# A change to a kernel

A Trainium2 kernel in raw Bass. Each change is traced through the code before it is run; then its result is given, and at the end why.

## The inputs

From the reference program:

~~~python
kernel_name = 'mk_metaformer_d1_conv_nchw128_348d61'
_drawn_inputs = setup_inputs
def setup_inputs(seed: int = 0):
    np.random.seed(seed)
    _w = jnp.asarray
    def _rec_inputs():
        import jax
        import jax.numpy as jnp
        _gk = jax.random.key(seed)
        x = -0.000125 + 0.9999 * jax.random.normal(jax.random.fold_in(_gk, 1), (16, 128, 128, 128), jnp.float32)
        return x
    x = _rec_inputs()
    def _L0_conv_setup():
        import jax, jax.numpy as jnp
        import numpy as np
        HEADS = 4
        DIM_HEAD = 32
        DIM = 128
        HIDDEN = HEADS * DIM_HEAD
        key = jax.random.key(seed)
        k1, k2, k3, k4 = jax.random.split(key, 4)
        b, c, h, w = (16, DIM, 128, 128)
        x = jax.random.normal(k1, (b, c, h, w), dtype=jnp.float32)
        w_qkv = jax.random.normal(k2, (HIDDEN * 3, DIM), dtype=jnp.float32) * (1.0 / np.sqrt(DIM))
        w_out = jax.random.normal(k3, (DIM, HIDDEN), dtype=jnp.float32) * (1.0 / np.sqrt(HIDDEN))
        b_out = jax.random.normal(k4, (DIM,), dtype=jnp.float32) * 0.01
        g = jnp.ones((DIM,), dtype=jnp.float32)
        return {'x': x, 'w_qkv': w_qkv, 'w_out': w_out, 'b_out': b_out, 'g': g}
    _L0_conv_all = _L0_conv_setup()
    _L0_conv_in = {k: v for k, v in _L0_conv_all.items() if k in ('w_qkv', 'w_out', 'b_out', 'g', )}
    del _L0_conv_all
    def _L0_ffn_setup():
        import jax, jax.numpy as jnp
        import numpy as np
        BN_EPS = 1e-05
        key = jax.random.key(seed)
        k1, k2, k3 = jax.random.split(key, 3)
        B, T, I, H = (64, 2048, 128, 128)
        x = jax.random.normal(k1, (B, T, I), dtype=jnp.float32)
        W = jax.random.normal(k2, (H, I), dtype=jnp.float32) * (1.0 / np.sqrt(I))
        V = jnp.linalg.qr(jax.random.normal(k3, (H, H), dtype=jnp.float32))[0]
        gamma = jnp.ones((H,), dtype=jnp.float32)
        beta = jnp.zeros((H,), dtype=jnp.float32)
        return {'x': x, 'W': W, 'V': V, 'gamma': gamma, 'beta': beta}
    _L0_ffn_all = _L0_ffn_setup()
    _L0_ffn_in = {k: v for k, v in _L0_ffn_all.items() if k in ('W', 'V', 'gamma', 'beta', )}
    del _L0_ffn_all
    return {
        "x": x,
        "L0_conv_w_qkv": _L0_conv_in["w_qkv"],
        "L0_conv_w_out": _L0_conv_in["w_out"],
        "L0_conv_b_out": _L0_conv_in["b_out"],
        "L0_conv_g": _L0_conv_in["g"],
        "L0_ffn_W": _L0_ffn_in["W"],
        "L0_ffn_V": _L0_ffn_in["V"],
        "L0_ffn_gamma": _L0_ffn_in["gamma"],
        "L0_ffn_beta": _L0_ffn_in["beta"],
    }
def setup_inputs(seed=0):
    import zlib
    import numpy as np
    out = dict(_drawn_inputs(seed))
    spreads = {'L0_conv_g': (1.0, 0.2), 'L0_ffn_gamma': (1.0, 0.6), 'L0_ffn_beta': (0.0, 0.556)}
    factors = {'L0_conv_w_qkv': 8.0, 'L0_conv_w_out': 8.0}
    for name, (base, spread) in spreads.items():
        noise = np.random.default_rng([zlib.crc32(name.encode()), seed]).standard_normal(out[name].shape)
        drawn = base * np.exp(spread * noise) if base else spread * noise
        out[name] = jnp.asarray(drawn.astype(out[name].dtype))
    for name, factor in factors.items():
        out[name] = (out[name] * factor).astype(out[name].dtype)
    return out
~~~

## The kernel

This version passes the check below. Parts that the changes do not touch are left out, as marked.

~~~python
import numpy as np
import concourse.bass as bass
from concourse import mybir
from contextlib import ExitStack
F32 = mybir.dt.float32
I32 = mybir.dt.int32
ALU = mybir.AluOpType
ACT = mybir.ActivationFunctionType
AX = mybir.AxisListType.X
C = 128
HEADS = 4
DH = C // HEADS
CH = 512
TL = CH // 128
SEG = 1024
SG = 4
ST = CH // SG
# ... lines 18 to 27 left out
def build(nc, x, w_qkv, w_out, b_out, g, W, V, gamma, beta, out):
    B, _, N = x.shape
    NC = N // CH
    J = N // SEG
    NB = SEG // T
    COLS = B * J
    CC = COLS // 2
    XP = 1
    IPM = SEG // ST
    TOK = B * N
    assert J % SG == 0 and IPM % 4 == 0 and ST % T == 0 and SG % XP == 0 and NB % 2 == 0 and CC * GS <= 512
    assert WARM <= NG // 2
    assert B % 2 == 0 and ST == 2 * T and NB % 4 == 0
    assert WARM % 2 == 0 and CC % Q == 0 and CC == C and C == 4 * Q and XP == 1
# ... lines 42 to 47 stand in the diff
            return ctx.enter_context(nc.semaphore(name))
        def sb(name, shape, dt=F32, stack=ctx):
            return stack.enter_context(nc.sbuf_tensor(name, shape, dt))
        bank = [ctx.enter_context(nc.psum_tensor(f"bank{i}", [C, 512], F32)) for i in range(8)]
        ident = sb("ident", [C, C])
        VT = sb("VT", [C, C])
        WzT = sb("WzT", [C, C])
        zbias = sb("zbias", [C, 1])
        r_all = sb("r_all", [C, TOK // C])
        r_t = [sb(f"r_t{p}", [C, COLS // Q, T]) for p in range(2)]
        y = [sb(f"y{c}", [C, RING, GS, CC]) for c in range(2)]
        y_start = [sb(f"y_start{c}", [C, CC]) for c in range(2)]
        n_sweeps = sb("n_sweeps", [1, 1], I32)
        w_in, ident_ok = sem("w_in"), sem("ident_ok")
# ... lines 62 to 71 stand in the diff
            sem(s) for s in ("img_init", "img_rz", "gs_sb", "gT_ps", "gT_sb", "ctx_ps", "ctx_sb", "m_ps", "m_sb"))
        x2_in = [sem(f"x2_in{i}") for i in range(4)]
        q_in = [sem(f"q_in{i}") for i in range(4)]
        o_ps, o_sq, o_sum, o_var, o_rstd, o_nrm, on_ps, x1_sb, x1T_ps, s_bn, s_mv, s_var, s_rstd, gram_ps, s_kept, thT_sb = (
            sem(s) for s in ("o_ps", "o_sq", "o_sum", "o_var", "o_rstd", "o_nrm", "on_ps", "x1_sb", "x1T_ps", "s_bn", "s_mv", "s_var",
                             "s_rstd", "gram_ps", "s_kept", "thT_sb"))
        W_mid, qkv_mid = sem("W_mid"), sem("qkv_mid")
        x1_st = [sem(f"x1_st{i}") for i in range(4)]
        r_perm, rT_ps, rT_sb, r_st = (sem(s) for s in ("r_perm", "rT_ps", "rT_sb", "r_st"))
        bn_c, bn_ps, bn_var, bn_veps, bn_rstd, bn_w, bn_wps, bn_done = (
            sem(s) for s in ("bn_c", "bn_ps", "bn_var", "bn_veps", "bn_rstd", "bn_w", "bn_wps", "bn_done"))
        settled = {e.engine: sem(f"settled_{n}") for n, e in (("sp", nc.sync), ("pool", nc.gpsimd), ("dve", nc.vector))}
        r_in = [sem(f"r_in{p}") for p in range(2)]
        x1_in = [[sem(f"x1_in{c}{p}") for p in range(2)] for c in range(2)]
        out_st = [[sem(f"out_st{c}{p}") for p in range(2)] for c in range(2)]
        start_ok = [sem(f"start_ok{c}") for c in range(2)]
        r_wide = [sem(f"r_wide{c}") for c in range(2)]
        th_ok = [sem(f"th_ok{c}") for c in range(2)]
        z_done = [sem(f"z_done{c}") for c in range(2)]
        pre_ps = [sem(f"pre_ps{c}") for c in range(2)]
        y_sb = [sem(f"y_sb{c}") for c in range(2)]
        slot_free = [sem(f"slot_free{c}") for c in range(2)]
        a = ExitStack()
        def sa(name, shape, dt=F32):
            return sb(name, shape, dt, a)
# ... lines 97 to 103 left out
        WoT = sa("WoT", [C, C])
        bias_rows = sa("bias_rows", [C, C])
        WT = sa("WT", [C, C])
        head_mask = sa("head_mask", [C, C])
        tmp = sa("tmp", [C, C])
        small = sa("small", [C, 16])
        cert_row = sa("cert_row", [1, 4])
        minus_half = sa("minus_half", [C, TL])
        veps = sa("veps", [C, 3, TL])
        zeros = sa("zeros", [C, 2 * (C + 1)])
        rP = sa("rP", [C, 2, IPM, CC])
        rT = sa("rT", [C, 2, SEG])
        cov = sa("cov", [C, C + 1])
        Wz = sa("Wz", [C, C])
# ... lines 118 to 127 stand in the diff
        alpha = sa("alpha", [C, 4])
        Gs = sa("Gs", [C, C])
        GT = sa("GT", [C, C])
        ctxT = sa("ctxT", [C, C])
        MT = sa("MT", [C, C])
        ek = sa("ek", [C, 2, CH])
        ekT = sa("ekT", [C, 2, CH])
        q_mx = sa("q_mx", [C, TL * HEADS])
        qs = sa("qs", [C, 4, CH])
        q_sum = sa("q_sum", [C, TL * HEADS])
        q_inv = sa("q_inv", [C, 2, TL * HEADS])
        qhT = sa("qhT", [C, 2, CH])
        q_image = sa("q_image", [C, N])
        x2in = sa("x2in", [C, 4, CH])
        qin = sa("qin", [C, 4, CH])
        sq = sa("sq", [C, 2, CH])
        ssq = sa("ssq", [C, 2, TL])
        orstd = sa("orstd", [C, 2, TL])
        onT = sa("onT", [C, 2, CH])
        s6 = sa("s6", [C, TL, 6])
        smv = sa("smv", [C, 2, TL, 2])
        srstd = sa("srstd", [C, 2, TL])
        thT = sa("thT", [C, 2, TL, C + 1])
# ... lines 151 to 157 stand in the diff
        class Step:
            def __init__(self, b, s, k=None, last=B):
                self.b, self.s, self.k, self.last = b, s, k, last
            def has(self, lag):
                if not isinstance(self.b, int):
                    assert 2 * NC + self.s >= lag
                    return True
                n, end = self.b * NC + self.s - lag, (B if lag < NC else self.last) * NC
                if self.k is not None:
                    assert (0 <= n) == (0 <= n + NC - 1 - self.s) and (n < end) == (n + NC - 1 - self.s < end)
                return 0 <= n < end
            def upto(self, lag):
                return self.b * NC + (0 if self.k is None else self.k * 4) + self.s - lag + 1
            def slot(self, lag, ring):
                return (self.s - lag) % ring
            def in_slot(self, lag, ring):
                return self.b * (NC // ring) + (0 if self.k is None else self.k * (4 // ring)) + (self.s - lag) // ring + 1
# ... lines 175 to 183 left out
            def has(self, lag):
                if self.k is not None:
                    assert lag <= self.s < self.s + NC - HEAD
                return 0 <= self.s - lag < NC
# ... lines 188 to 210 left out
        r_banks = [[bank[3], bank[4]], [bank[6], bank[7]]]
# ... lines 212 to 222 left out
        z_b = [[bank[1], bank[2]], [bank[3], bank[4]]]
        r_b = [[bank[5], bank[0]], [bank[6], bank[7]]]
# ... lines 225 to 233 left out
        def scan_dma(sp):
# ... lines 235 to 240 left out
            with sp.Fori(0, sweeps) as w:
                start, turns = w * SWEEP + WARM, w * (NB // 2)
                def loads_r(blk, p, used):
                    if used is not None:
                        for c in range(2):
                            sp.wait_ge(th_ok[c], used)
                            settle(sp)
                    load_r(blk, p)
                def reload(c, blk, p, stored):
                    sp.wait_ge(out_st[c][p], stored * 16 * (B // 2))
                    settle(sp)
                    load_x1(sp, c, blk, p)
                def store(c, p, until, lo, hi, n, between=None):
                    sp.wait_ge(slot_free[c], w * SWEEP + RING + until)
                    settle(sp)
# ... lines 256 to 289 left out
                for p in range(2):
                    sp.wait_ge(out_st[0][p], (turns + NB // 2) * 16 * (B // 2))
                    settle(sp)
                    sp.wait_ge(out_st[1][p], ((late_stored + NB // 2 + 1) if p == 0 else (turns + NB // 2)) * 16 * (B // 2))
                    settle(sp)
# ... lines 295 to 344 left out
        def scan_vector(dve):
            def block_steps(group, p, loaded, first, ahead, skip=0):
                n = NG - skip
                def widen(g, c):
# ... lines 349 to 353 left out
                    dve.transpose(r_b[c][g % 2][:], r_t[q][:, c * (CC // Q):(c + 1) * (CC // Q), h * GS:(h + 1) * GS]
                                  .rearrange("p i u -> p u i").unsqueeze(3).to_broadcast([C, GS, CC // Q, Q])).then_inc(r_wide[c], 1)
                def scale(g, c):
# ... lines 357 to 365 left out
                    dve.tensor_tensor(th_t[c][:, g % 2], x1_t[c][tile][:, :, h * GS:(h + 1) * GS].rearrange("p q u -> p u q"),
                                      r_b[c][g % 2][:].rearrange("p (u q) -> p u q", u=GS), ALU.mult).then_inc(th_ok[c], 1)
                def turn(g, c):
# ... lines 369 to 372 left out
                    scale(g, c)
# ... lines 374 to 417 left out
        def _(sp):
# ... lines 419 to 425 left out
            sp.dma_start(b_rows[:], b_out.partition_broadcast(C)).then_inc(w_in, 16)
# ... lines 427 to 429 left out
            def load_a1(b, c):
                sp.dma_start(xin[:, c % 4, :].rearrange("c (s n) -> c s n", n=ST), chunk(b, c)).then_inc(x_in[c % 4], 16)
            def load_x2(b, c):
                sp.dma_start(x2in[:, c % 4, :].rearrange("c (s n) -> c s n", n=ST), chunk(b, c)).then_inc(x2_in[c % 4], 16)
            def load_q(c):
                sp.dma_start(qin[:, c % 4, :], q_image[:, c * CH:(c + 1) * CH]).then_inc(q_in[c % 4], 16)
            def store_x1(half, b, c):
                cols = bass.ds(b * J + (SG * (c // IPM) - half * CC), SG)
                src = x1o[:, c % 4, :].rearrange("c (s n) -> c s n", n=ST)
                blk, done = c % IPM * 2, x1_st[c % 4]
                if half == 0:
                    for k in range(2):
                        sp.dma_start(x1_s[0][blk + k, :, cols, :], src[:, :, k * T:(k + 1) * T]).then_inc(done, 16)
                    sp.sem_inc(done, 16)
                else:
                    sp.dma_start(x1_s[1][blk, :, cols, T // 2:T], src[:, :, 0:T // 2]).then_inc(done, 16)
                    sp.dma_start(x1_s[1][blk + 1, :, cols, :], src[:, :, T // 2:T // 2 + T]).then_inc(done, 16)
                    sp.dma_start(x1_s[1][(blk + 2) % NB, :, cols, 0:T // 2], src[:, :, T // 2 + T:ST]).then_inc(done, 16)
            def of(b, s):
                return (b + s // NC, s % NC)
# ... lines 450 to 458 stand in the diff
                        if S.has(A2):
# ... lines 460 to 471 stand in the diff
            with sp.Fori(2, B // 2 + 1) as b:
                image(b, NC, (0, 0))
            image(B // 2 + 1, NC, (0, 1))
            with sp.Fori(B // 2 + 2, B - 1) as b:
                image(b, NC, (1, 1))
            image(B - 1, NC, (1, 1))
            image(B, NC, (1, 1))
            image(B + 1, TAIL, (1, 1))
            for u in range(4):
                sp.wait_ge(x1_st[u], B * (NC // 4) * 48)
            sp.wait_ge(gram_ps, B * NC)
            load_x1(sp, 0, NB - 1, 1)
            load_x1(sp, 1, 0, 0)
# ... lines 485 to 487 left out
        def _(pe):
# ... lines 489 to 492 left out
            for i, s in enumerate(srcs):
                pe.transpose(bank[1][:, i * C:(i + 1) * C], s, ident[:]).then_inc(wT_ps, 1)
            pe.wait_ge(W_mid, 1)
            for i, s in enumerate([W_in[:], V_in[:]]):
                pe.transpose(bank[2][:, i * C:(i + 1) * C], s, ident[:]).then_inc(wT_ps, 1)
            pe.wait_ge(wT_sb, 6)
            pe.matmul(bank[3][:, 0:C], VT[:], VT[:], start=True, stop=True).then_inc(wT_ps, 1)
            pe.wait_ge(cert, 1)
            pe.transpose(bank[3][0:1, C:2 * C], small[:, 0:1], ident[:]).then_inc(wT_ps, 1)
            pe.matmul(bank[0][:, 0:2 * (C + 1)], zeros[:, 0:C], zeros[:], start=True, stop=False, skip_group_check=True)
            pe.wait_ge(setup, 1)
            def tile(t):
                return slice(t * C, (t + 1) * C)
            def step(S):
                if S.has(0):
                    pe.wait_ge(x_in[S.slot(0, 4)], 16 * S.in_slot(0, 4))
                    if S.has(1):
                        pe.wait_ge(xT_sb, S.upto(1))
                    for t in range(TL):
                        i = pe.transpose(xT_b[:, tile(t)], xin[:, S.slot(0, 4), tile(t)], ident[:])
                    i.then_inc(xT_ps, 1)
                if S.has(A2):
                    pe.wait_ge(q_in[S.slot(A2, 4)], 16 * S.in_slot(A2, 4))
                    if S.at(D):
                        pe.wait_ge(m_sb, S.b)
                    if S.has(A2 + 1):
                        pe.wait_ge(o_nrm, S.upto(A2 + 1))
                    for t in range(TL):
                        i = pe.matmul(o_b[:, tile(t)], qin[:, S.slot(A2, 4), tile(t)], MT[:], start=True, stop=True)
                    i.then_inc(o_ps, 1)
                if S.has(A2 + 1):
                    pe.wait_ge(o_nrm, S.upto(A2 + 1))
                    if S.has(5):
                        pe.wait_ge(qh_sb, S.upto(5))
                    for t in range(TL):
                        i = pe.transpose(oq_b[:, tile(t)], onT[:, S.slot(A2 + 1, 2), tile(t)], ident[:])
# ... lines 529 to 545 stand in the diff
                    if S.has(3):
                        pe.wait_ge(ek_sb, S.upto(3))
                    pe.matmul(k_b[:], WkT[:], xh[:, S.slot(2, 2), :], start=True, stop=True).then_inc(k_ps, 1)
                    if S.has(3):
                        pe.wait_ge(q_sub, S.upto(3))
                    if S.at(4):
                        pe.wait_ge(gT_sb, S.b)
                    if S.at(5):
                        pe.wait_ge(ctx_sb, S.b)
                    if S.at(6):
                        pe.wait_ge(m_sb, S.b)
                    for t in range(TL):
                        i = pe.matmul(q_b[:, tile(t)], xh[:, S.slot(2, 2), tile(t)], WqT[:], start=True, stop=True)
                    i.then_inc(q_ps, 1)
                if S.has(4):
                    pe.wait_ge(q_nrm, S.upto(4))
                    if S.has(A2 + 1):
                        pe.wait_ge(x1_sb, S.upto(A2 + 1))
                    for t in range(TL):
                        i = pe.transpose(oq_b[:, tile(t)], qhT[:, S.slot(4, 2), tile(t)], ident[:])
                    i.then_inc(qh_ps, 1)
                if S.has(A2 + 2):
                    pe.wait_ge(x1_sb, S.upto(A2 + 2))
                    if S.has(A2 + 3):
                        pe.wait_ge(thT_sb, S.upto(A2 + 3))
                    for t in range(TL):
                        i = pe.transpose(x1T_b[:, tile(t)], x1o[:, S.slot(A2 + 2, 4), tile(t)], ident[:])
                    i.then_inc(x1T_ps, 1)
                if S.has(A2 + 4):
                    pe.wait_ge(thT_sb, S.upto(A2 + 4))
                    if S.has(3):
                        pe.wait_ge(g_res, S.upto(3))
                    if S.at(3):
                        pe.wait_ge(gs_sb, S.b)
                    for t in range(TL):
# ... lines 581 to 593 stand in the diff
                    if S.s == 3:
                        pe.wait_ge(gs_sb, S.b)
                        pe.transpose(q_b[:, 0:C], Gs[:], ident[:]).then_inc(gT_ps, 1)
                    elif S.s == 4:
                        pe.wait_ge(gT_sb, S.b)
                        pe.matmul(q_b[:, 0:C], WvT[:], GT[:], start=True, stop=True).then_inc(ctx_ps, 1)
                    else:
                        pe.wait_ge(ctx_sb, S.b)
                        pe.matmul(q_b[:, 0:C], ctxT[:], WoT[:], start=True, stop=True).then_inc(m_ps, 1)
            def tail(S):
                if S.has(0):
                    pe.wait_ge(q_in[S.slot(0, 4)], 16 * S.in_slot(0, 4))
                    if S.k is None and S.s < 2:
                        pe.wait_ge(m_sb, B)
                        pe.wait_ge(o_nrm, (B - 1) * NC)
                        pe.wait_ge(ek_sb, B * NC)
# ... lines 610 to 614 left out
                if S.has(2):
                    pe.wait_ge(o_nrm, S.upto(2))
                    pe.wait_ge(x1_sb, S.upto(3))
                    if S.k is None and S.s == 2:
                        pe.wait_ge(qh_sb, B * NC)
                    for t in range(TL):
                        i = pe.transpose(oq_b[:, tile(t)], onT[:, S.slot(2, 2), tile(t)], ident[:])
                    i.then_inc(on_ps, 1)
                if S.has(3):
# ... lines 624 to 628 left out
                    for t in range(TL):
                        i = pe.transpose(x1T_t[S.slot(3, 2)][:, tile(t)], x1o[:, S.slot(3, 4), tile(t)], ident[:])
# ... lines 631 to 638 left out
            for half in range(2):
                pe.wait_ge(r_perm, half + 1)
                for i in range(IPM):
                    t = pe.transpose(r_banks[half][i // 4][:, i % 4 * C:(i % 4 + 1) * C], rP[:, half, i, :], ident[:])
                    if i % 4 == 3:
                        t.then_inc(rT_ps, 1)
            pe.wait_ge(bn_c, 1)
            pe.matmul(bank[1][:, 0:C + 1], WT[:], cov[:], start=True, stop=True).then_inc(bn_ps, 1)
            pe.wait_ge(bn_w, 1)
            pe.transpose(bank[2][:, 0:C], Wz[:], ident[:]).then_inc(bn_wps, 1)
            pe.wait_ge(bn_done, 1)
            scan_tensor(pe)
        @block.scalar
        def _(act):
            act.wait_ge(wT_ps, 6)
            for i, d in enumerate([WqT[:], WkT[:], WvT[:], WoT[:]]):
                act.copy(d, bank[1][:, i * C:(i + 1) * C]).then_inc(wT_sb, 1)
# ... lines 656 to 666 stand in the diff
                if S.has(A2):
                    act.wait_ge(o_ps, S.upto(A2))
                    if S.has(A2 + 2):
                        act.wait_ge(o_sum, S.upto(A2 + 2))
                    act.activation(sq[:, S.slot(A2, 2), :], o_b[:], ACT.Square).then_inc(o_sq, 1)
                if S.has(3):
                    act.wait_ge(q_sub, S.upto(3))
                    act.activation(qs[:, S.slot(3, 4), :], qs[:, S.slot(3, 4), :], ACT.Exp).then_inc(q_exp, 1)
                if S.has(A2 + 3):
                    p = S.slot(A2 + 3, 2)
                    act.wait_ge(s_rstd, S.upto(A2 + 3))
                    if S.has(A2 + 5):
                        act.wait_ge(gram_ps, S.upto(A2 + 5))
                    for t in range(TL):
                        i = act.activation(thT[:, p, t, 0:C], x1T_b[:, t * C:(t + 1) * C], ACT.Copy, scale=srstd[:, p, t:t + 1])
# ... lines 682 to 695 stand in the diff
                    if S.has(A2 + 2):
                        act.wait_ge(on_ps, S.upto(A2 + 2))
                    for t in range(TL):
                        i = act.activation(onT[:, p, t * C:(t + 1) * C], o_b[:, t * C:(t + 1) * C], ACT.Copy,
                                           scale=orstd[:, p, t:t + 1])
                    i.then_inc(o_nrm, 1)
                if S.has(2):
                    act.wait_ge(k_max, S.upto(2))
                    if S.has(4):
                        act.wait_ge(ekT_ps, S.upto(4))
                    p = S.slot(2, 2)
                    act.activation(ek[:, p, :], k_b[:], ACT.Exp, bias=nmax[:, p:p + 1]).then_inc(ek_sb, 1)
                if S.has(4):
                    act.wait_ge(qh_ps, S.upto(4))
                    if S.has(4 + NC):
                        act.wait_ge(q_in[S.slot(4 + A2, 4)], 16 * S.in_slot(4 + NC, 4))
                    act.copy(q_image[:, bass.ds(S.in_image(4) * CH, CH)], oq_b[:]).then_inc(qh_sb, 1)
                if S.has(2):
                    if S.has(6):
                        act.wait_ge(g_res, S.upto(6))
                    a4, p = S.slot(2, 4), S.slot(2, 2)
                    act.activation(alpha[:, a4:a4 + 1], nmax[:, 1 - p:2 - p], ACT.Exp, bias=nmax[:, p:p + 1], scale=-1.0).then_inc(al_sb, 1)
            def tail(S):
                if S.has(5):
# ... lines 720 to 722 left out
                    for t in range(TL):
                        i = act.activation(thT[:, p, t, 0:C], x1T_t[p][:, t * C:(t + 1) * C], ACT.Copy, scale=srstd[:, p, t:t + 1])
# ... lines 725 to 730 left out
                if S.has(1):
# ... lines 732 to 734 left out
                    for t in range(TL):
                        i = act.activation(onT[:, p, t * C:(t + 1) * C], o_t[p][:, t * C:(t + 1) * C], ACT.Copy,
                                           scale=orstd[:, p, t:t + 1])
                    i.then_inc(o_nrm, 1)
            images(act, step, tail)
            for half in range(2):
                for i in range(2):
                    act.wait_ge(rT_ps, 2 * half + i + 1)
                    act.copy(rT[:, half, i * 512:(i + 1) * 512], r_banks[half][i][:]).then_inc(rT_sb, 1)
# ... lines 744 to 747 left out
        def _(pool):
            pool.memset(minus_half[:], -0.5)
            pool.memset(ident[:], 0.0).then_inc(setup_pool, 1)
            pool.wait_ge(setup_pool, 1)
            pool.affine_select(out=ident[:], in_=ident[:], compare_op=ALU.not_equal, fill=1.0, base=0,
                               pattern=[[-1, C]], channel_multiplier=1).then_inc(ident_ok, 1)
            def step(S):
                if S.has(A2 + 3):
                    p = S.slot(A2 + 3, 2)
                    pool.wait_ge(s_mv, S.upto(A2 + 3))
                    if S.has(A2 + 4):
                        pool.wait_ge(s_rstd, S.upto(A2 + 4))
                    settle(pool)
                    pool.tensor_scalar(veps[:, 2, :], smv[:, p, :, 1], 1e-5, None, ALU.add).then_inc(s_var, 1)
                    if S.has(A2 + 5):
                        pool.wait_ge(thT_sb, S.upto(A2 + 5))
# ... lines 764 to 769 stand in the diff
                        pool.wait_ge(qh_ps, S.upto(6))
                    pool.tensor_tensor(qhT[:, S.slot(4, 2), :].rearrange("q (h d) -> q h d", d=DH),
                                       qs[:, S.slot(4, 4), :].rearrange("q (h d) -> q h d", d=DH),
                                       q_inv[:, S.slot(4, 2), :].unsqueeze(2).to_broadcast([C, TL * HEADS, DH]),
                                       ALU.mult).then_inc(q_nrm, 1)
                if S.has(A2):
                    p = S.slot(A2, 2)
                    pool.wait_ge(o_sum, S.upto(A2))
                    if S.has(A2 + 1):
                        pool.wait_ge(o_rstd, S.upto(A2 + 1))
                    settle(pool)
                    pool.tensor_scalar(veps[:, 1, :], ssq[:, p, :], 1.0 / C, 1e-5, ALU.mult, ALU.add).then_inc(o_var, 1)
                    if S.has(A2 + 2):
# ... lines 783 to 796 stand in the diff
                if S.has(0):
                    p = S.slot(0, 2)
                    pool.wait_ge(x_mv, S.upto(0))
                    if S.has(1):
# ... lines 801 to 810 stand in the diff
                    pool.wait_ge(s_mv, S.upto(4))
                    pool.wait_ge(s_rstd, S.upto(5))
                    settle(pool)
                    pool.tensor_scalar(veps[:, 2, :], smv[:, p, :, 1], 1e-5, None, ALU.add).then_inc(s_var, 1)
                    pool.wait_ge(thT_sb, S.upto(6))
                    pool.wait_ge(s_kept, S.upto(6))
                    pool.wait_ge(s_var, S.upto(4))
                    pool.tensor_tensor(srstd[:, p, :], veps[:, 2, :], minus_half[:], ALU.pow).then_inc(s_rstd, 1)
                if S.has(0):
                    p = S.slot(0, 2)
                    pool.wait_ge(o_sum, S.upto(0))
                    pool.wait_ge(o_rstd, S.upto(1))
                    settle(pool)
                    pool.tensor_scalar(veps[:, 1, :], ssq[:, p, :], 1.0 / C, 1e-5, ALU.mult, ALU.add).then_inc(o_var, 1)
                    pool.wait_ge(o_nrm, S.upto(2))
                    pool.wait_ge(o_var, S.upto(0))
                    pool.tensor_tensor(orstd[:, p, :], veps[:, 1, :], minus_half[:], ALU.pow).then_inc(o_rstd, 1)
# ... lines 828 to 833 left out
            pool.wait_ge(bn_veps, 1)
            pool.tensor_tensor(small[:, 10:11], small[:, 13:14], minus_half[:, 0:1], ALU.pow).then_inc(bn_rstd, 1)
            pool.wait_ge(bn_done, 1)
            scan_pool(pool)
        @block.vector
        def _(dve):
            step_n = [0]
            def chain(ins):
                step_n[0] += 1
                ins.then_inc(dve_chain, 1)
                dve.wait_ge(dve_chain, step_n[0])
            chain(dve.memset(head_mask[:], 0.0))
            for h in range(HEADS):
# ... lines 847 to 854 stand in the diff
            dve.tensor_tensor(wqkv_in[:], wqkv_in[:], w_mean[:].unsqueeze(2).to_broadcast([C, 3, C]), ALU.subtract).then_inc(qkv_mid, 1)
            chain(dve.tensor_reduce(small[:, 3:4], b_rows[:], AX, ALU.add))
            chain(dve.tensor_scalar(small[:, 4:5], small[:, 3:4], 1.0 / C, None, ALU.mult))
            chain(dve.tensor_scalar(bias_rows[:], b_rows[:], small[:, 4:5], 1.0 / HEADS, ALU.subtract, ALU.mult))
            chain(dve.tensor_reduce(small[:, 14:15], W_in[:], AX, ALU.add))
            chain(dve.tensor_scalar(small[:, 15:16], small[:, 14:15], 1.0 / C, None, ALU.mult))
            dve.tensor_scalar(W_in[:], W_in[:], small[:, 15:16], None, ALU.subtract).then_inc(W_mid, 1)
            dve.wait_ge(W_mid, 1)
            dve.wait_ge(wT_sb, 6)
            chain(dve.tensor_reduce(small[:, 1:2], WoT[:], AX, ALU.add))
            chain(dve.tensor_scalar(small[:, 2:3], small[:, 1:2], 1.0 / C, None, ALU.mult))
            chain(dve.tensor_scalar(WoT[:], WoT[:], small[:, 2:3], None, ALU.subtract))
            dve.wait_ge(wT_ps, 7)
            dve.tensor_reduce(small[:, 0:1], bank[3][:, 0:C], AX, ALU.add, apply_absolute_value=True).then_inc(cert, 1)
            dve.wait_ge(wT_ps, 8)
            chain(dve.tensor_reduce(cert_row[:, 0:1], bank[3][0:1, C:2 * C], AX, ALU.max))
            chain(dve.tensor_scalar(cert_row[:, 1:2], cert_row[:, 0:1], CONTRACT, None, ALU.is_le))
            dve.tensor_scalar(n_sweeps[:], cert_row[:, 1:2], float(1 - J), float(J), ALU.mult, ALU.add).then_inc(setup, 1)
            def step(S):
                if S.has(0):
                    dve.wait_ge(xT_ps, S.upto(0))
                    if S.has(1):
                        dve.wait_ge(x_mv, S.upto(1))
                    for t in range(TL):
                        i = dve.bn_stats(bn6[:, t, :], xT_b[:, t * C:(t + 1) * C])
                    i.then_inc(x_bn, 1)
                if S.at(5):
                    dve.wait_ge(ctx_ps, S.b)
                    dve.tensor_tensor(ctxT[:], q_b[:, 0:C], head_mask[:], ALU.mult).then_inc(ctx_sb, 1)
# ... lines 884 to 888 left out
                if S.has(A2 + 1):
                    u = S.slot(A2 + 1, 4)
                    dve.wait_ge(on_ps, S.upto(A2 + 1))
                    dve.wait_ge(x2_in[u], 16 * S.in_slot(A2 + 1, 4))
                    if S.has(A2 + 5):
                        dve.wait_ge(x1T_ps, S.upto(A2 + 5))
                        dve.wait_ge(x1_st[u], 48 * S.in_slot(A2 + 5, 4))
                    dve.scalar_tensor_tensor(x1o[:, u, :], oq_b[:], cols_in[:, 2:3], x2in[:, u, :], ALU.mult, ALU.add).then_inc(x1_sb, 1)
# ... lines 897 to 902 left out
                if S.has(0):
                    p = S.slot(0, 2)
                    if S.has(2):
                        dve.wait_ge(x_var, S.upto(2))
                    dve.wait_ge(x_bn, S.upto(0))
                    settle(dve)
                    for t in range(TL):
                        i = dve.bn_aggr(mv[:, p, t, :], bn6[:, t, :])
                    i.then_inc(x_mv, 1)
                if S.at(3):
                    dve.wait_ge(g_ps, S.b * NC)
                    if S.has(A2 + 5):
                        dve.wait_ge(gram_ps, S.upto(A2 + 5))
# ... lines 916 to 921 stand in the diff
                        dve.wait_ge(g_ps, S.upto(4))
                    if S.has(A2 + 5):
                        dve.wait_ge(gram_ps, S.upto(A2 + 5))
                    if S.at(3):
                        dve.wait_ge(gs_sb, S.b)
                    a4 = S.slot(3, 4)
                    dve.tensor_scalar(G, G, alpha[:, a4:a4 + 1], None, ALU.mult).then_inc(g_res, 1)
                if S.has(2):
                    dve.wait_ge(k_ps, S.upto(2))
                    if S.has(3):
                        dve.wait_ge(k_max, S.upto(3))
                    dve.tensor_reduce(ncmax[:], k_b[:], AX, ALU.max, negate=True).then_inc(kc_max, 1)
                    dve.wait_ge(q_ps, S.upto(2))
# ... lines 935 to 939 left out
                    if S.has(3):
                        dve.wait_ge(al_sb, S.upto(3))
# ... lines 942 to 944 left out
                    dve.wait_ge(kc_max, S.upto(2))
                    dve.tensor_scalar(nmax[:, p:p + 1], ncmax[:], nmax[:, 1 - p:2 - p], None, ALU.min).then_inc(k_max, 1)
# ... lines 947 to 949 left out
                    dve.tensor_tensor(qs[:, S.slot(2, 4), :].rearrange("q (h d) -> q h d", d=DH), qv,
                                      q_mx[:].unsqueeze(2).to_broadcast([C, TL * HEADS, DH]), ALU.subtract).then_inc(q_sub, 1)
# ... lines 952 to 963 left out
                if S.has(A2 + 2):
# ... lines 965 to 968 left out
                    settle(dve)
# ... lines 970 to 972 left out
                if S.has(3):
# ... lines 974 to 976 left out
                    dve.reciprocal(q_inv[:, S.slot(3, 2), :], q_sum[:]).then_inc(q_rec, 1)
            def tail(S):
                if S.has(2):
                    u = S.slot(2, 4)
                    dve.wait_ge(on_ps, S.upto(2))
                    dve.wait_ge(x2_in[u], 16 * S.in_slot(2, 4))
                    dve.wait_ge(x1T_ps, S.upto(6))
                    dve.wait_ge(x1_st[u], 48 * S.in_slot(6, 4))
                    dve.scalar_tensor_tensor(x1o[:, u, :], oq_b[:], cols_in[:, 2:3], x2in[:, u, :], ALU.mult, ALU.add).then_inc(x1_sb, 1)
# ... lines 986 to 990 left out
                if S.has(3):
# ... lines 992 to 999 left out
                    settle(dve)
# ... lines 1001 to 1009 left out
            dve.tensor_scalar(cov[:], gram, 1.0 / TOK, None, ALU.mult).then_inc(bn_c, 1)
            dve.wait_ge(bn_ps, 1)
            chain(dve.tensor_tensor(tmp[:], bank[1][:, 0:C], W_in[:], ALU.mult))
            chain(dve.tensor_reduce(small[:, 6:7], tmp[:], AX, ALU.add))
            chain(dve.tensor_copy(small[:, 7:8], bank[1][:, C:C + 1]))
            chain(dve.tensor_tensor(small[:, 8:9], small[:, 7:8], small[:, 7:8], ALU.mult))
            dve.tensor_tensor(small[:, 9:10], small[:, 6:7], small[:, 8:9], ALU.subtract).then_inc(bn_var, 1)
            dve.wait_ge(bn_rstd, 1)
            chain(dve.tensor_tensor(small[:, 11:12], small[:, 10:11], cols_in[:, 0:1], ALU.mult))
            dve.tensor_scalar(Wz[:], W_in[:], small[:, 11:12], None, ALU.mult).then_inc(bn_w, 1)
            chain(dve.tensor_tensor(small[:, 12:13], small[:, 7:8], small[:, 11:12], ALU.mult))
            chain(dve.tensor_tensor(zbias[:], cols_in[:, 1:2], small[:, 12:13], ALU.subtract))
            dve.wait_ge(bn_wps, 1)
            dve.tensor_copy(WzT[:], bank[2][:, 0:C]).then_inc(bn_done, 1)
            scan_vector(dve)
_INS = ["x", "L0_conv_w_qkv", "L0_conv_w_out", "L0_conv_g", "L0_conv_b_out", "L0_ffn_W", "L0_ffn_V", "L0_ffn_gamma", "L0_ffn_beta"]
def program(nc, shapes):
    t = {n: nc.dram_tensor(f"in_{n}", s, F32, kind="ExternalInput").ap() for n, s in shapes.items()}
    out = nc.dram_tensor("out", shapes["x"], F32, kind="ExternalOutput").ap()
# ... lines 1029 to 1039 left out
~~~

## The check

Each version is built for the chip and then run in the instruction-level simulator with its race detector on. The run must end, and the outputs must be finite and agree with the reference within bounds. A version can fail by a data race, a semaphore race, a deadlock, NaN or inf, wrong values, a read of memory that it has not written, or a refusal by the build. The simulator fills memory that was never written with NaN and refuses most reads of bytes that still belong to an earlier tile. The race detector takes semaphore waits and drains, with what follows from them, as order. Queue order serves between TensorE's matmuls and transposes, except in the row-tile case below; on another engine it does not order a compute instruction's write after an earlier compute instruction's read, whatever the distance. It also counts as data races, when nothing orders them, two engines on one PSUM bank and 32-partition quadrant, reads included; two matmuls from different row tiles of one tiling mode into one bank and quadrant; and two Pool instructions in which different Q7 cores both read or both write the same 16 partitions, the cores being counted from each operand's start partition. A wait on an engine's compute instruction covers its earlier compute instructions. Most reads of SBUF or PSUM bytes last written under another tensor's name are refused, padding included.

## Change 1, to the kernel above

~~~diff
--- before.py
+++ after.py
@@ -42,6 +42,7 @@
     assert NC > FIRST + 8 and NC % 8 == 0 and B >= 4 and B % 2 == 0
     x1_s = [nc.dram_tensor(f"x1_scratch{c}", (NB, C, CC, T), F32).ap() for c in range(2)]
     r_s = nc.dram_tensor("r_scratch", (NB, Q, COLS // Q, T), F32).ap()
+    row_s = nc.dram_tensor("row_scratch", (2, CH), F32).ap()
     x_v = x.rearrange("b c (m s n) -> b c m s n", s=SG, n=SEG)
     with ExitStack() as ctx:
         def sem(name):
@@ -62,10 +63,12 @@
         wT_ps, cert = sem("wT_ps"), sem("cert")
         wT_sb, setup, setup_pool, dve_chain = (sem(s) for s in ("wT_sb", "setup", "setup_pool", "dve_chain"))
         x_in = [sem(f"x_in{i}") for i in range(4)]
-        xT_ps, x_bn, xT_sb, x_mv, x_var, x_rstd, ln = (
-            sem(s) for s in ("xT_ps", "x_bn", "xT_sb", "x_mv", "x_var", "x_rstd", "ln"))
-        xh_ps, xh_sb, k_ps, kc_max, k_max, al_sb, ek_sb, ekT_ps, ekT_sb, g_res, g_ps = (
-            sem(s) for s in ("xh_ps", "xh_sb", "k_ps", "kc_max", "k_max", "al_sb", "ek_sb", "ekT_ps", "ekT_sb", "g_res", "g_ps"))
+        xT_ps, x_bn, xT_sb, x_mv, x_var, x_rstd, x_std = (
+            sem(s) for s in ("xT_ps", "x_bn", "xT_sb", "x_mv", "x_var", "x_rstd", "x_std"))
+        row_st = [sem(f"row_st{i}") for i in range(2)]
+        row_in = [sem(f"row_in{i}") for i in range(2)]
+        xh_sb, k_ps, kc_max, k_max, al_sb, ek_sb, ekT_ps, ekT_sb, g_res, g_ps = (
+            sem(s) for s in ("xh_sb", "k_ps", "kc_max", "k_max", "al_sb", "ek_sb", "ekT_ps", "ekT_sb", "g_res", "g_ps"))
         q_ps, q_max, q_sub, q_exp, q_tot, q_rec, q_nrm, qh_ps, qh_sb = (
             sem(s) for s in ("q_ps", "q_max", "q_sub", "q_exp", "q_tot", "q_rec", "q_nrm", "qh_ps", "qh_sb"))
         img_init, img_rz, gs_sb, gT_ps, gT_sb, ctx_ps, ctx_sb, m_ps, m_sb = (
@@ -118,10 +121,10 @@
         xin = sa("xin", [C, 4, CH])
         bn6 = sa("bn6", [C, TL, 6])
         mv = sa("mv", [C, 2, TL, 2])
-        rstd = sa("rstd", [C, 2, TL])
+        rstd = sa("rstd", [C, 4, TL])
+        rows = sa("rows", [C, 2, CH])
         w_mean = sa("w_mean", [C, 3])
-        xTs = sa("xTs", [C, 2, CH])
-        xhT = sa("xhT", [C, 4, TL, C + 1])
+        xTs = sa("xTs", [C, 4, TL, C + 1])
         xh = sa("xh", [C, 2, CH])
         nmax = sa("nmax", [C, 2])
         ncmax = sa("ncmax", [C, 1])
@@ -151,7 +154,7 @@
         x1o = sa("x1o", [C, 4, CH])
         gram, G = bank[0][:, 0:C + 1], bank[0][:, C + 1:2 * (C + 1)]
         xT_b, k_b, q_b, o_b, x1T_b = bank[1], bank[2], bank[3], bank[4], bank[5]
-        kx_b, oq_b = bank[6], bank[7]
+        ekT_b, oq_b = bank[6], bank[7]
         o_t, x1T_t = [o_b, k_b], [x1T_b, q_b]
         def settle(eng):
             eng.sem_inc(settled[eng.engine], 1)
@@ -450,9 +453,16 @@
             def image(b, steps, halves):
                 for s in range(steps):
                     S = Step(b, s)
-                    if S.has(-4):
-                        sp.wait_ge(xT_ps, S.upto(0))
-                        load_a1(*of(b, s + 4))
+                    if S.has(1):
+                        row = row_s[S.slot(1, 2)]
+                        sp.wait_ge(x_rstd, S.upto(1))
+                        if S.has(3):
+                            sp.wait_ge(xh_sb, S.upto(3))
+                        sp.dma_start(row.rearrange("(t p) -> p t", p=C), rstd[:, S.slot(1, 4), :]).then_inc(row_st[S.slot(1, 2)], 16)
+                    if S.has(-2):
+                        if S.has(2):
+                            sp.wait_ge(xh_sb, S.upto(2))
+                        load_a1(*of(b, s + 2))
                     if S.has(A2 - 4):
                         sp.wait_ge(qh_sb, S.upto(A2 - 4))
                         settle(sp)
@@ -460,12 +470,15 @@
                             sp.wait_ge(o_ps, S.upto(A2))
                         settle(sp)
                         load_q(of(b, s - A2 + 4)[1])
+                    if S.has(1):
+                        sp.wait_ge(row_st[S.slot(1, 2)], 16 * S.in_slot(1, 2))
+                        sp.dma_start(rows[:, S.slot(1, 2), :], row.partition_broadcast(C)).then_inc(row_in[S.slot(1, 2)], 16)
                     if S.has(A2 + 1):
                         sp.wait_ge(x1_sb, S.upto(A2 + 1))
                         store_x1(halves[s >= D + 1], *of(b, s - A2 - 1))
                     if S.has(A2 - 3):
                         load_x2(*of(b, s - A2 + 3))
-            for i in range(4):
+            for i in range(2):
                 load_a1(0, i)
             image(0, NC, (0, 0))
             image(1, NC, (0, 0))
@@ -529,17 +542,18 @@
                     i.then_inc(on_ps, 1)
                 if S.has(4):
                     pe.wait_ge(g_res, S.upto(4))
+                    pe.wait_ge(x_std, S.upto(4))
                     pe.wait_ge(ekT_sb, S.upto(4))
                     for t in range(TL):
-                        i = pe.matmul(G, ekT[:, S.slot(4, 2), tile(t)], xhT[:, S.slot(4, 4), t, :], start=False, stop=False,
+                        i = pe.matmul(G, ekT[:, S.slot(4, 2), tile(t)], xTs[:, S.slot(4, 4), t, :], start=False, stop=False,
                                       skip_group_check=True)
                     i.then_inc(g_ps, 1)
                 if S.has(3):
                     pe.wait_ge(ek_sb, S.upto(3))
-                    if S.has(2):
-                        pe.wait_ge(xh_sb, S.upto(2))
-                    for t in range(TL):
-                        i = pe.transpose(kx_b[:, tile(t)], ek[:, S.slot(3, 2), tile(t)], ident[:])
+                    if S.has(4):
+                        pe.wait_ge(ekT_sb, S.upto(4))
+                    for t in range(TL):
+                        i = pe.transpose(ekT_b[:, tile(t)], ek[:, S.slot(3, 2), tile(t)], ident[:])
                     i.then_inc(ekT_ps, 1)
                 if S.has(2):
                     pe.wait_ge(xh_sb, S.upto(2))
@@ -581,13 +595,6 @@
                         i = pe.matmul(gram, thT[:, S.slot(A2 + 4, 2), t, 0:C], thT[:, S.slot(A2 + 4, 2), t, :], start=False, stop=False,
                                       skip_group_check=True)
                     i.then_inc(gram_ps, 1)
-                if S.has(1):
-                    pe.wait_ge(ln, S.upto(1))
-                    if S.has(3):
-                        pe.wait_ge(ekT_sb, S.upto(3))
-                    for t in range(TL):
-                        i = pe.transpose(kx_b[:, tile(t)], xhT[:, S.slot(1, 4), t, 0:C], ident[:])
-                    i.then_inc(xh_ps, 1)
                 if S.at(3) or S.at(4) or S.at(5):
                     if S.has(2):
                         pe.wait_ge(q_sub, S.upto(2))
@@ -656,11 +663,6 @@
             for i, d in enumerate([WT[:], VT[:]]):
                 act.copy(d, bank[2][:, i * C:(i + 1) * C]).then_inc(wT_sb, 1)
             def step(S):
-                if S.has(2):
-                    act.wait_ge(xh_ps, S.upto(2))
-                    if S.has(4):
-                        act.wait_ge(q_ps, S.upto(4))
-                    act.copy(xh[:, S.slot(2, 2), :], kx_b[:]).then_inc(xh_sb, 1)
                 if S.at(4):
                     act.wait_ge(gT_ps, S.b)
                     act.copy(GT[:], q_b[:, 0:C]).then_inc(gT_sb, 1)
@@ -682,14 +684,18 @@
                     i.then_inc(thT_sb, 1)
                 if S.has(0):
                     act.wait_ge(x_bn, S.upto(0))
-                    if S.has(2):
-                        act.wait_ge(ln, S.upto(2))
-                    act.copy(xTs[:, S.slot(0, 2), :], xT_b[:]).then_inc(xT_sb, 1)
+                    if S.has(4):
+                        act.wait_ge(g_ps, S.upto(4))
+                    act.copy(xTs[:, S.slot(0, 4), :, 0:C], xT_b[:].rearrange("n (t c) -> n t c", c=C)).then_inc(xT_sb, 1)
                 if S.has(3):
                     act.wait_ge(ekT_ps, S.upto(3))
                     if S.has(5):
                         act.wait_ge(g_ps, S.upto(5))
-                    act.copy(ekT[:, S.slot(3, 2), :], kx_b[:]).then_inc(ekT_sb, 1)
+                    act.wait_ge(x_rstd, S.upto(3))
+                    for t in range(TL):
+                        i = act.activation(ekT[:, S.slot(3, 2), t * C:(t + 1) * C], ekT_b[:, t * C:(t + 1) * C], ACT.Copy,
+                                           scale=rstd[:, S.slot(3, 4), t:t + 1])
+                    i.then_inc(ekT_sb, 1)
                 if S.has(A2):
                     p = S.slot(A2, 2)
                     act.wait_ge(o_rstd, S.upto(A2))
@@ -764,6 +770,12 @@
                         pool.wait_ge(s_kept, S.upto(A2 + 5))
                     pool.wait_ge(s_var, S.upto(A2 + 3))
                     pool.tensor_tensor(srstd[:, p, :], veps[:, 2, :], minus_half[:], ALU.pow).then_inc(s_rstd, 1)
+                if S.has(2):
+                    pool.wait_ge(x_in[S.slot(2, 4)], 16 * S.in_slot(2, 4))
+                    if S.has(4):
+                        pool.wait_ge(q_ps, S.upto(4))
+                    pool.wait_ge(row_in[S.slot(2, 2)], 16 * S.in_slot(2, 2))
+                    pool.tensor_tensor(xh[:, S.slot(2, 2), :], xin[:, S.slot(2, 4), :], rows[:, S.slot(2, 2), :], ALU.mult).then_inc(xh_sb, 1)
                 if S.has(4):
                     pool.wait_ge(q_rec, S.upto(4))
                     if S.has(6):
@@ -783,14 +795,6 @@
                         pool.wait_ge(o_nrm, S.upto(A2 + 2))
                     pool.wait_ge(o_var, S.upto(A2))
                     pool.tensor_tensor(orstd[:, p, :], veps[:, 1, :], minus_half[:], ALU.pow).then_inc(o_rstd, 1)
-                if S.has(1):
-                    p = S.slot(1, 2)
-                    pool.wait_ge(x_rstd, S.upto(1))
-                    pool.wait_ge(xT_sb, S.upto(1))
-                    if S.has(5):
-                        pool.wait_ge(g_ps, S.upto(5))
-                    pool.tensor_tensor(xhT[:, S.slot(1, 4), :, 0:C], xTs[:, p, :].rearrange("n (t c) -> n t c", c=C),
-                                       rstd[:, p, :].unsqueeze(2).to_broadcast([C, TL, C]), ALU.mult).then_inc(ln, 1)
                 if S.has(A2 + 3):
                     pool.wait_ge(s_rstd, S.upto(A2 + 3))
                     pool.tensor_copy(r_all[:, bass.ds((S.upto(A2 + 3) - 1) * TL, TL)], srstd[:, S.slot(A2 + 3, 2), :]).then_inc(s_kept, 1)
@@ -801,10 +805,10 @@
                         pool.wait_ge(x_rstd, S.upto(1))
                     settle(pool)
                     pool.tensor_scalar(veps[:, 0, :], mv[:, p, :, 1], 1e-6, None, ALU.add).then_inc(x_var, 1)
-                    if S.has(2):
-                        pool.wait_ge(ln, S.upto(2))
+                    if S.has(4):
+                        pool.wait_ge(ekT_sb, S.upto(4))
                     pool.wait_ge(x_var, S.upto(0))
-                    pool.tensor_tensor(rstd[:, p, :], veps[:, 0, :], minus_half[:], ALU.pow).then_inc(x_rstd, 1)
+                    pool.tensor_tensor(rstd[:, S.slot(0, 4), :], veps[:, 0, :], minus_half[:], ALU.pow).then_inc(x_rstd, 1)
             def tail(S):
                 if S.has(4):
                     p = S.slot(4, 2)
@@ -847,8 +851,6 @@
                 dve.memset(head_mask[h * DH:(h + 1) * DH, h * DH:(h + 1) * DH], 1.0)
             dve.memset(zeros[:], 0.0)
             chain(dve.memset(thT[:, :, :, C:C + 1], 1.0))
-            for i in range(4):
-                chain(dve.memset(xhT[:, i, :, C:C + 1], 1.0))
             dve.wait_ge(w_in, 8 * 16)
             chain(dve.tensor_reduce(w_mean[:], wqkv_in[:], AX, ALU.add))
             chain(dve.tensor_scalar(w_mean[:], w_mean[:], 1.0 / C, None, ALU.mult))
@@ -916,6 +918,11 @@
                     dve.reciprocal(small[:, 5:6], G[:, C:C + 1]).then_inc(img_rz, 1)
                     dve.wait_ge(img_rz, S.b)
                     dve.tensor_scalar(Gs[:], G[:, 0:C], small[:, 5:6], DH ** -0.5 / N, ALU.mult, ALU.mult).then_inc(gs_sb, 1)
+                if S.has(1):
+                    dve.wait_ge(x_rstd, S.upto(1))
+                    if S.has(5):
+                        dve.wait_ge(g_ps, S.upto(5))
+                    dve.reciprocal(xTs[:, S.slot(1, 4), :, C], rstd[:, S.slot(1, 4), :]).then_inc(x_std, 1)
                 if S.has(3):
                     dve.wait_ge(al_sb, S.upto(3))
                     if S.has(4):
~~~

### Trace

1. The diff, in order.
- Adds the DRAM tensor `row_s` (2, 512).
- Semaphores: `ln` and `xh_ps` go; `x_std`, `row_st[2]` and `row_in[2]` come.
- Buffers: `rstd` goes to 4 slots; `rows` [C,2,512] is new; `xTs` becomes [C,4,TL,C+1]; `xhT` goes.
- `kx_b` is renamed `ekT_b`, still bank 6.
- SP: row store, x load with a lead of 2 instead of 4, row broadcast load, two first loads.
- PE: the G matmul reads `xTs` and waits `x_std`; the ek transpose waits `ekT_sb(4)`; the xh transpose goes.
- ACT: the xh copy goes; the `xTs` copy has 4 slots and waits `g_ps(4)`; `ekT` is scaled by `rstd`.
- Pool: xh = xin * rows; `xhT` goes; the `rstd` write waits `ekT_sb(4)`.
- DVE: the ones memset goes; a reciprocal writes `xTs` column C.

2. Arithmetic. Before, `xhT = xTs * rstd` with no mean removed, because `wqkv_in` is centred by `w_mean`. Now G = sum of (ek·rstd)·x over tokens, the same product. Column C gives ek·rstd·(1/rstd) = ek, the softmax sum. `rstd[p, t]` belongs to token t*128+p. The store through `"(t p) -> p t"` puts it at element t*128+p, which is the column order of `xin`. After the ek transpose, tokens lie on partitions, so `scale=rstd[:, slot, t:t+1]` is per token. Values agree up to rounding.

3. `xin` and `x_in`. NC = 16384/512 = 32. Tiles 0 and 1 are loaded first. Step 0 loads tile 2 and step 1 tile 3, without a wait, into empty slots. Step 2 waits `xh_sb` >= 1 and loads tile 4 into slot 0. Is the PE transpose of tile 0 finished by then? xh 0 waited `row_in`, whose DMA followed `x_rstd`, then `x_mv`, `x_bn`, `xT_ps`. It is. Pool waits `x_in[0]` >= 16 before xh 0, so the next increment on that semaphore follows both waits on it. In the last real image, s=30 gives n = 15*32+32 = 512, not below 512, so loading ends at tile 511.

4. `row_s`, `rows`, `row_st`, `row_in`. SP at step 1 waits `x_rstd` >= 1, stores row 0, waits `row_st[0]` >= 16*(0+0//2+1) = 16, and loads `rows` slot 0. Step 3 reuses slot 0 for tile 2: `S.has(3)` waits `xh_sb` >= 1, and xh 0 had waited `row_in[0]` >= 16. Thus both the old reader of `rows` and the old DRAM read of `row_s[0]` are complete. At s=0 of image 1, slot(1,2) = 1 and in_slot = 16 + (-1)//2 + 1 = 16, the sixteenth odd tile. On Pool, with k, in_slot adds 2k for ring 2 and k for ring 4; four steps advance two and one, as needed. After the last image, image B at s=0 still handles tile 511, because `has(1)` gives n = 511. Could one count be filled by two DMAs in flight? Each is waited in full before its successor on that semaphore is issued.

5. `rstd`, 4 slots. Pool writes tile s over tile s-4 after `ekT_sb(4)`. Readers of tile s-4 are ACT (that very increment), the DVE reciprocal and the row store. `ekT` of tile n follows `ekT_ps`, `ek_sb` and `k_max(n)`, which DVE issues at step n+2, after its reciprocal at step n+1; a wait on an engine's compute instruction covers its earlier compute instructions. The row store was waited by SP before `row_in(n)`, and Pool waited that at its step n+2. No reader is left out.

6. `xTs`. ACT writes tile s after `g_ps(4)`, the old tile's last reader. DVE writes column C of tile s-1 after `g_ps(5)`, again the old tile. The bytes 0:C and C are disjoint. PE waits `x_std(4)` for the column; where is its wait for the copy? `ekT_sb(4)` is a later ACT instruction than the copy of that tile, so it covers it, also for tile 511 where the `xT_sb` wait is absent. Every column is written before its first read, so the lost memset is not missed.

7. `xh` and bank 6. Pool rewrites an `xh` slot after `q_ps(4)`; the k matmul precedes the q matmul on PE. PE waits `xh_sb(2)`. Bank 6 now carries only ek transposes: the write waits `ekT_sb(4)` and the ACT read waits `ekT_ps(3)`. The later r transposes into bank 6 follow the last G matmul, which waited `ekT_sb` for tile 511.

8. Removed waits. Removing ACT's `xh_ps` and `q_ps(4)` leaves its other PSUM reads in `step` with `gT_ps`, `o_ps`, `s_rstd`, `x_bn`, `ekT_ps`, `o_rstd`, `k_max`, `qh_ps`. Pool's `xT_sb(1)` guarded only `xTs`, which Pool no longer reads. SP's `xT_ps(0)` guarded only `xin`.

9. Deadlock? PE step s needs `xh_sb` of s-2, which needs SP step s-1 to reach its broadcast. That SP step waits `x_rstd(s-2)` (Pool step s-2), `xh_sb(s-3)` (Pool step s-1), an older `qh_sb`, and `o_ps` at step s-1, which PE emits before its lag-2 part. Pool step s-1 needs `row_in(s-3)`, from SP step s-2. The x load for PE step s came at SP step s-2. ACT's copy at s waits `g_ps(s-4)` from PE step s; before it PE needs ACT only through step s-1 (`xT_sb(1)`, `o_nrm(A2+1)`, `qh_sb(5)`, `ekT_sb(4)`). DVE's reciprocal needs the end of Pool step s-1. ACT's q_image copy may wait a q load of SP step s at latest; that SP step needs `xh_sb(s-2)` and `o_ps(s)`, neither dependent on that copy. The values of A2 and D are in left-out lines. Every printed edge points to an earlier step or earlier in the same step.

10. Legality and space. The Pool operands are all SBUF [128,512]. The reciprocal writes [C,TL] at step C+1 into SBUF. The row store writes 4-byte runs, 512 elements: the Trainium skill, on DMA bandwidth and descriptors, says a strided last dim lowers to one descriptor per element, slow but far under 65,535 per engine. Whether the builder demands a flag for it stands in no printed line. `row.partition_broadcast(C)` has the form already used for `b_out`. SBUF per partition: +32 (`rstd`) +4096 (`rows`) +8256-4096 (`xTs`) -8256 (`xhT`) = +32 bytes. Semaphores grow by 3, to 120 of the 256 on the core, of which some are reserved.

11. End of phase. SP waits `gram_ps` >= B*NC before loading scan data. PE's earlier G matmuls waited `x_std` and `ekT_sb`, and its q matmuls followed `row_in` through `xh_sb`, so the new buffers are idle by then.

12. Weighing. No fault was met. The riskiest new access is the `rows` and `row_s` reuse, closed by `sp.wait_ge(xh_sb, S.upto(3))`. What doubt remains is the builder's view of the strided row store and the left-out constants. The forecast is that the version passes.

Verdict before the run: it passes the check (chance of passing: 80 in 100).

### Result

The version was refused by the build.

~~~text
ValueError: Your last dimension for row_scratch ap.ap=[[1, 128], [128, 4]] isn't contiguous! This results in O(n) DMAs for 1 element each. Fix or silence with `dma_start(..., allow_slow_non_contiguous=True)` or `with nc.allow_non_contiguous_dma(reason=...)`, which add [1, 1] padding
  line 1036, in program: build(nc, t["x"].rearrange("b c h w -> b c (h w)"), t["L0_conv_w_qkv"], t["L0_conv_w_out"], t["L0_conv_b_out"],
  line 420, in build: @block.sync
  line 483, in _: image(0, NC, (0, 0))
  line 461, in image: sp.dma_start(row.rearrange("(t p) -> p t", p=C), rstd[:, S.slot(1, 4), :]).then_inc(row_st[S.slot(1, 2)], 16)
~~~

## Trying a fix

The message refuses the `row_scratch` side of the row store. Its pattern `[[1, 128], [128, 4]]` comes from change 1's `row.rearrange("(t p) -> p t", p=C)`: partition p and tile t go to element t*128+p, so the last dimension has 4 elements at step 128 and each one is its own transfer. Step 10 noticed the stride but left the builder's view open. The SBUF side, `rstd[:, slot, :]`, is contiguous in t. The repair makes the DRAM side contiguous in t too: element p*4+t. The broadcast then carries `rows` in that order, so Pool must read it with t outer and p inner to match `xin`. Permuting the on-chip read is suitable because a compute operand may step along its partition, and the builder's flag stays untouched.

~~~diff
--- before.py
+++ after.py
@@ -459,5 +459,5 @@
                         if S.has(3):
                             sp.wait_ge(xh_sb, S.upto(3))
-                        sp.dma_start(row.rearrange("(t p) -> p t", p=C), rstd[:, S.slot(1, 4), :]).then_inc(row_st[S.slot(1, 2)], 16)
+                        sp.dma_start(row.rearrange("(p t) -> p t", t=TL), rstd[:, S.slot(1, 4), :]).then_inc(row_st[S.slot(1, 2)], 16)
                     if S.has(-2):
                         if S.has(2):
@@ -776,5 +776,7 @@
                         pool.wait_ge(q_ps, S.upto(4))
                     pool.wait_ge(row_in[S.slot(2, 2)], 16 * S.in_slot(2, 2))
-                    pool.tensor_tensor(xh[:, S.slot(2, 2), :], xin[:, S.slot(2, 4), :], rows[:, S.slot(2, 2), :], ALU.mult).then_inc(xh_sb, 1)
+                    pool.tensor_tensor(xh[:, S.slot(2, 2), :].rearrange("c (t p) -> c t p", p=C),
+                                       xin[:, S.slot(2, 4), :].rearrange("c (t p) -> c t p", p=C),
+                                       rows[:, S.slot(2, 2), :].rearrange("c (p t) -> c t p", t=TL), ALU.mult).then_inc(xh_sb, 1)
                 if S.has(4):
                     pool.wait_ge(q_rec, S.upto(4))
~~~

The DRAM pattern becomes `[[4, 128], [1, 4]]`, contiguous in its last dimension, and the broadcast reads one contiguous row. Pool reads `rows` at p*4+t for `xin` element t*128+p, which is the token's own `rstd`. Bytes, slots, semaphores and space stay as they were, so the ordering traced in steps 3 to 9 still applies. The risk is a second fault that the refusal hid, in ordering or in left-out constants; a pass is likelier. Chance of passing: 80 in 100.

The patched version failed with a data race.

~~~text
PsumBankConflict: PSUM bank conflict (core 0): PE WRITE(bank7) and the earlier Activation READ(bank7) both use PSUM bank 7, partitions 0-31, and nothing orders them: the earlier instruction is Activation instruction #27 and engine PE is only synchronized with Activation instructions through #26. Two engines may not access one 2048-byte PSUM bank within the same 32-partition quadrant at the same time, reads included and whether or not their bytes overlap (here partitions 0-127 on Activation and 0-127 on PE): the bank is one single-ported RAM per partition and the hardware does not arbitrate. On trn2 the NEFF runs to completion and NRT reports TRAINIUM_NC_ERROR_TYPE_PSUM_COLLISION (NRT_EXEC_COMPLETED_WITH_ERR, code 1004), a colliding read can return corrupted data and a colliding Activation or DVE write is mostly dropped; measured for every pairing of a PE write, an Activation read or write and a DVE read or write in one block, clean across quadrants and across banks. Order the two with a semaphore wait, or put them on different banks. (neuron-cc's scheduler fences such pairs, in a pas
~~~

### A second try, on top of the first

The build now accepts the row store; a second fault that the refusal hid shows, in the message as far as it is printed. Bank 7 is `oq_b`. By the printed lines ACT issues 6 setup copies, 13 instructions in steps 0 to 3, then in step 4 `Exp`, the `xTs` copy, four `ekT` pieces and `ek` (#26), and then the `q_image` copy (#27). PE's step 5 waits `ek_sb(3)`, reaching #26, then transposes `qhT` into bank 7. Change 1 removed ACT's `xh` copy, which opened ACT's step 5; PE's `xh_sb(2)` wait had covered #27 through it, and now names Pool. Only `on` transposes wait `qh_sb(5)`, and they are absent before A2+1. The `qhT` transposes need that wait themselves. PE's other printed bank writes carry waits for their readers.

~~~diff
--- before.py
+++ after.py
@@ -574,4 +574,6 @@
                 if S.has(4):
                     pe.wait_ge(q_nrm, S.upto(4))
+                    if S.has(5):
+                        pe.wait_ge(qh_sb, S.upto(5))
                     if S.has(A2 + 1):
                         pe.wait_ge(x1_sb, S.upto(A2 + 1))
~~~

At step 5 PE now waits `qh_sb` >= 1, which is instruction #27, and each later step waits for the previous tile's copy out of bank 7. That copy needs only PE's preceding step and, in later images, an older q load, so no cycle arises; once A2+1 is active the same count was already waited for. The remaining risk is another order that ACT's `xh` copy gave to a left-out line; a pass is likelier. Chance of passing: 80 in 100.

The patched version passed the check.

The run confirms that the build accepts the `"(p t) -> p t"` store with the permuted `rows` read, that the values agree and that bank 7 is ordered; the patched version was not run on a chip. The patches cure both faults. The whole change stays. PE only gives up starting the early `qhT` transposes while ACT still reads bank 7, an overlap that was the fault itself. Neither hunk of the first patch was tested alone. The second try's count of ACT instructions rests on `A2` and `S.at`, which stand in left-out lines; it agrees with the #26 and #27 of the message.

## Why change 1 failed

The rule that decides the first fault comes from the first message: in a raw Bass kernel like this one, a DMA whose last dimension is not contiguous is refused unless the call or a context allows it. The Trainium skill's DMA page gives the reason, one descriptor per element. Before the change there was no row store.

The second fault has its own rule, from the check and the Trainium skill's PSUM page: two engines may not use one PSUM bank and 32-partition quadrant at once, reads included, so a semaphore wait has to order them. What protected bank 7 before was a wait on ACT's `xh` copy, which followed the `q_image` copy in ACT's order; a wait on an engine's compute instruction covers its earlier compute instructions.

On a chip. The build refuses this version, so no program exists and nothing reaches a chip.

The trace in hindsight. Step 10 reached the line and the arithmetic: it noted "4-byte runs, 512 elements" and one descriptor per element. It then treated this as a cost only and left open whether a flag is needed. The printed `"(t p) -> p t"` beside a call without an allowing argument was the place to decide.

The forecast in step 12 that the version passes is false. Step 8 is incomplete: what it says of the waits holds, but it listed ACT's PSUM reads and missed what the removed ACT `xh` copy ordered for PE. Step 7 names the wait `xh_sb(2)` without asking which ACT instructions it had covered. The second try's run bears this out: with the `qh_sb` wait at `S.upto(5)` under `if S.has(4):`, the patched version passes.

To carry over. When a change adds a DMA through a rearranged view, write out the [step, count] pairs and check that the last dimension has step 1 or that the call or a context around it explicitly allows otherwise. When a semaphore's producer moves to another engine, list which earlier instructions of the old engine its waits used to cover.
